# A change to a kernel

A Trainium2 kernel in Tile for eight cores. Each change is traced through the code before it is run; then its result is given, and at the end why.

## The inputs

From the reference program:

~~~python
kernel_name = 'mk_seq_postln_d1_jaxref_r8_d91f28'
~~~

The reference program's inputs, by name, type and shape, before any split over the cores:

~~~text
L0_attn_x: bfloat16 [8, 512, 256]
L0_attn_w_qkv: bfloat16 [256, 768]
L0_attn_w_out: bfloat16 [256, 256]
L0_ffn_gate_w: bfloat16 [16, 256]
L0_ffn_gate_b: bfloat16 [16]
L0_ffn_w1: bfloat16 [16, 176, 256]
L0_ffn_b1: bfloat16 [16, 176]
L0_ffn_w2: bfloat16 [16, 256, 176]
L0_ffn_b2: bfloat16 [16, 256]
L0_ffn_w3: bfloat16 [16, 176, 256]
L0_ffn_b3: bfloat16 [16, 176]
L0_ffn_ws1: bfloat16 [352, 256]
L0_ffn_bs1: bfloat16 [352]
L0_ffn_ws2: bfloat16 [256, 352]
L0_ffn_bs2: bfloat16 [256]
L0_ffn_ws3: bfloat16 [352, 256]
L0_ffn_bs3: bfloat16 [352]
~~~

## The kernel

This version passes the check below.

~~~python
import concourse.bass as bass
import concourse.tile as tile
from concourse import mybir
BF = mybir.dt.bfloat16
F32 = mybir.dt.float32
FH = mybir.dt.float16
AF = mybir.ActivationFunctionType
ALU = mybir.AluOpType
AX = mybir.AxisListType
NT = 25
def input_shard_spec():
    return {"L0_attn_x": (("core_a", "core_b", "hbm"), None, None)}
def kernel(tc, ins, outs):
    nc = tc.nc
    x2 = ins["L0_attn_x"][:, :, :].rearrange("a s d -> (a s) d")
    out = outs[0]
    PE, DVE, ACT, POOL, SP = nc.tensor, nc.vector, nc.scalar, nc.gpsimd, nc.sync
    with tc.sbuf_pool(name="const", bufs=1) as cp, tc.sbuf_pool(name="work", bufs=2) as wk, \
            tc.tile_pool(name="dr", bufs=1, space=bass.MemoryType.DRAM) as dp, \
            tc.psum_pool(name="ps", bufs=1) as ps:
        xT = cp.tile([128, 2, 512], BF, name="xT")
        wq = cp.tile([128, 2, 768], BF, name="wq")
        SP.dma_start_transpose(out=xT[:], in_=x2)
        wqd = ins["L0_attn_w_qkv"][:, :].rearrange("(k p) c -> p k c", p=128)
        ACT.dma_start(out=wq[:, :, 0:512], in_=wqd[:, :, 0:512])
        ACT.dma_start(out=wq[:, :, 512:768], in_=wqd[:, :, 512:768])
        wo = cp.tile([128, 2, 256], BF, name="wo")
        ACT.dma_start(out=wo[:], in_=ins["L0_attn_w_out"][:, :].rearrange("(k p) c -> p k c", p=128))
        bn = cp.tile([128, 128], BF, name="bn")
        b2a = cp.tile([17, 256], BF, name="b2a")
        gb = cp.tile([128, 16], BF, name="gb")
        gwT = cp.tile([128, 2, 16], BF, name="gwT")
        w1T = cp.tile([128, 2, 3168], BF, name="w1T")
        w3T = cp.tile([128, 2, 3168], BF, name="w3T")
        w2T = cp.tile([128, NT, 2, 128], BF, name="w2T")
        w2n = [cp.tile([128, 3200], BF, name=f"w2n{i}") for i in range(2)]
        wz = cp.tile([128, 512], BF, name="wz")
        DVE.memset(wz[:], 0.0)
        wh = cp.tile([128, 240], FH, name="wh")
        DVE.memset(wh[:], 0.0)
        DVE.memset(bn[:], 0.0)
        for dt in range(2):
            DVE.memset(w2n[dt][:, 3168:3200], 0.0)
        SP.dma_start_transpose(out=gwT[:], in_=ins["L0_ffn_gate_w"][:, :])
        SP.dma_start_transpose(out=w1T[:, :, 0:2816], in_=ins["L0_ffn_w1"][:, :, :].rearrange("e h d -> (e h) d"))
        SP.dma_start_transpose(out=w3T[:, :, 0:2816], in_=ins["L0_ffn_w3"][:, :, :].rearrange("e h d -> (e h) d"))
        SP.dma_start_transpose(out=w1T[:, :, 2816:3168], in_=ins["L0_ffn_ws1"][:, :])
        SP.dma_start_transpose(out=w3T[:, :, 2816:3168], in_=ins["L0_ffn_ws3"][:, :])
        for dt in range(2):
            ds = slice(dt * 128, dt * 128 + 128)
            SP.dma_start(out=w2n[dt][:, 2816:3168], in_=ins["L0_ffn_ws2"][ds, :])
            SP.dma_start(out=w2n[dt][:, 0:2816].rearrange("p (e h) -> p e h", e=16),
                         in_=ins["L0_ffn_w2"][:, ds, :].rearrange("e d h -> d e h"))
        for dt in range(2):
            SP.dma_start_transpose(out=w2T[:, :, dt, :], in_=w2n[dt][:])
        pm = cp.tile([128, 2], F32, name="pm")
        pz = cp.tile([128, 4], F32, name="pz")
        POOL.memset(pz[:], 1.0)
        POOL.affine_select(pz[:], pz[:], [[-32, 4]], ALU.is_ge, 0.0, base=0, channel_multiplier=1)
        POOL.affine_select(pz[:], pz[:], [[32, 4]], ALU.is_ge, 0.0, base=15, channel_multiplier=-1)
        POOL.tensor_tensor(pz[:, 0:2], pz[:, 0:2], pz[:, 2:4], op=ALU.add)
        POOL.tensor_tensor(pm[:, 0:1], pz[:, 0:1], pz[:, 1:2], op=ALU.add)
        POOL.tensor_scalar(pm[:, 1:2], pm[:, 0:1], -1.0, 1.0, op0=ALU.mult, op1=ALU.add)
        ident = cp.tile([128, 128], BF, name="ident")
        POOL.memset(ident[:], 1.0)
        POOL.affine_select(ident[:], ident[:], [[1, 128]], ALU.is_equal, 0.0, base=0, channel_multiplier=-1)
        warm = cp.tile([128, 1], F32, name="warm")
        ACT.activation(warm[:], wz[:, 0:1], AF.Exp)
        mhalf = cp.tile([128, 2], F32, name="mhalf")
        POOL.memset(mhalf[:], -0.5)
        for r0, bm, bs in ((0, "L0_ffn_b1", "L0_ffn_bs1"), (32, "L0_ffn_b3", "L0_ffn_bs3")):
            POOL.dma_start(out=bn[r0:r0 + 22, :], in_=ins[bm][:, :].flatten().rearrange("(t p) -> t p", p=128))
            POOL.dma_start(out=bn[r0 + 22:r0 + 24, :], in_=ins[bs][0:256].rearrange("(t p) -> t p", p=128))
            POOL.dma_start(out=bn[r0 + 24:r0 + 25, 0:96], in_=ins[bs][256:352].rearrange("(t p) -> t p", p=96))
        POOL.dma_start(out=gb[:], in_=ins["L0_ffn_gate_b"][:].partition_broadcast(128))
        POOL.dma_start(out=b2a[0:16, :], in_=ins["L0_ffn_b2"][:, :])
        POOL.dma_start(out=b2a[16:17, :], in_=ins["L0_ffn_bs2"][:].rearrange("(o d) -> o d", o=1))
        cmask = cp.tile([128, 128], BF, name="cmask")
        POOL.memset(cmask[:], 0.0)
        POOL.affine_select(cmask[:], cmask[:], [[-1, 128]], ALU.is_ge, -1e30, base=0, channel_multiplier=1)
        idh = cp.tile([128, 128], FH, name="idh")
        idf = cp.tile([128, 128], F32, name="idf")
        id2 = cp.tile([128, 2, 256], BF, name="id2")
        def identities():
            DVE.tensor_scalar(gwT[:], gwT[:], 0.5, None, op0=ALU.mult)
            DVE.memset(id2[:], 0.0)
            DVE.tensor_copy(idh[:], ident[:])
            DVE.tensor_copy(idf[:], ident[:])
            for k in range(2):
                DVE.tensor_copy(id2[:, k, k * 128:k * 128 + 128], ident[:])
        qT = [cp.tile([128, 2, 256], FH, name=f"qT{i}") for i in range(2)]
        kT = [[cp.tile([128, 2, 256], FH, name=f"kT{i}{par}") for i in range(2)] for par in range(2)]
        vaug = cp.tile([128, 4, 16, 17], FH, name="vaug")
        DVE.memset(vaug[:, :, :, 16:17], 1.0)
        chunks = [(0, 2), (2, 1), (3, 1)]
        NC = len(chunks)
        x1T = [cp.tile([128, 2, 128 * k], BF, name=f"x1T{c}") for c, (_, k) in enumerate(chunks)]
        cwT = [cp.tile([17, 128 * k], BF, name=f"cwT{c}") for c, (_, k) in enumerate(chunks)]
        cB = [cp.tile([128, 22, 128 * k], BF, name=f"cB{c}") for c, (_, k) in enumerate(chunks)]
        mine = [cp.tile([128, 256 * k + 2 * (c == 0)], BF, name=f"mine{c}") for c, (_, k) in enumerate(chunks)]
        every = [cp.tile([128, 8, 256 * k + 2 * (c == 0)], BF, name=f"every{c}") for c, (_, k) in enumerate(chunks)]
        bT = cp.tile([128, 64], F32, name="bT")
        ok = cp.tile([128, 4, 16], F32, name="ok")
        ones = cp.tile([128, 1], F32, name="ones")
        POOL.memset(ones[:], 1.0)
        bh = cp.tile([128, 32], F32, name="bh")
        def kk(hf):
            cs = slice(hf * 256, hf * 256 + 256)
            p = ps.tile([128, 2, 256], F32, name="pk", tag="m")
            for mt in range(2):
                for k in range(2):
                    PE.matmul(p[:, mt, :], lhsT=wq[:, k, 256 + mt * 128:256 + mt * 128 + 128], rhs=xT[:, k, cs],
                              start=(k == 0), stop=(k == 1))
            for par in range(2):
                DVE.tensor_scalar(kT[par][hf][:], p[:], pm[:, par:par + 1], None, op0=ALU.mult)
        def qq(hf):
            cs = slice(hf * 256, hf * 256 + 256)
            p = ps.tile([128, 2, 256], F32, name="pq", tag="h", bufs=2)
            for mt in range(2):
                for k in range(2):
                    PE.matmul(p[:, mt, :], lhsT=wq[:, k, mt * 128:mt * 128 + 128], rhs=xT[:, k, cs],
                              start=(k == 0), stop=(k == 1))
            if hf == 0:
                ACT.activation(qT[hf][:], p[:], AF.Copy)
            else:
                DVE.tensor_copy(qT[hf][:], p[:])
        def vv(hf):
            p = ps.tile([128, 2, 256], F32, name="qv", tag="h", bufs=2)
            for s in range(2):
                j = hf * 2 + s
                for k in range(2):
                    PE.matmul(p[:, s, :], lhsT=xT[:, k, j * 128:j * 128 + 128], rhs=wq[:, k, 512:768],
                              start=(k == 0), stop=(k == 1))
            DVE.tensor_copy(vaug[:, hf * 2:hf * 2 + 2, :, 0:16], p[:].rearrange("p s (h d) -> p s h d", d=16))
        def biases():
            bps = ps.tile([128, 64], BF, name="bps", tag="m")
            PE.transpose(bps[:], bn[0:64, :], ident[0:64, 0:64])
            DVE.tensor_copy(bT[:], bps[:])
            DVE.tensor_scalar(bh[:], bps[:, 0:32], 0.5, None, op0=ALU.mult)
        units = []
        for j in range(4):
            nh = (4, 2, 1, 1)[j]
            for a in range(4 // nh):
                for rp in (0, 2):
                    hs = [[8 * mt + 2 * r + par for mt in range(2) for par in range(2)][a * nh:a * nh + nh] for r in (rp, rp + 1)]
                    units.append((j, hs))
        def score(unit, sp):
            j, hs = unit
            w, nh = (j + 1) * 128, len(hs[0])
            st = sp.tile([128, 2, 512], F32, name="st", tag="st", bufs=2)
            for gi in range(nh):
                for i in range(j + 1):
                    for s in range(2):
                        h = hs[s][gi]
                        r = (h % 8) // 2
                        c = gi * w + i * 128
                        PE.matmul(st[:, s, c:c + 128], lhsT=kT[h % 2][i // 2][r * 32:r * 32 + 32, h // 8, (i % 2) * 128:(i % 2) * 128 + 128],
                                  rhs=qT[j // 2][r * 32:r * 32 + 32, h // 8, (j % 2) * 128:(j % 2) * 128 + 128], start=True, stop=True,
                                  tile_position=(r * 32, 0))
            pt = wk.tile([128, 2, 512], FH, name="pt", bufs=4)
            lexp[0] = ACT.activation(pt[:, :, 0:nh * w], st[:, :, 0:nh * w], AF.Exp, scale=0.25)
            dv = pt[:, :, 0:nh * w].rearrange("p s (g w) -> p s g w", g=nh)[:, :, :, j * 128:j * 128 + 128]
            lsel[0] = POOL.affine_select(dv, dv, [[0, 2], [0, nh], [1, 128]], ALU.is_ge, 0.0, base=0, channel_multiplier=-1)
            return pt
        def values(unit, pt, ob, warm, first):
            j, hs = unit
            for i in range(warm):
                PE.matmul(ob[:, 272:512], lhsT=pt[:, 0, 0:128], rhs=wh[:, 0:240], start=(first and i == 0), stop=True, skip_group_check=True)
            o = ob[:, 0:272].rearrange("p (h d) -> p h d", d=17)
            w = (j + 1) * 128
            for s in range(2):
                for gi, h in enumerate(hs[s]):
                    for i in range(j + 1):
                        c = gi * w + i * 128
                        PE.matmul(o[:, h, :], lhsT=pt[:, s, c:c + 128], rhs=vaug[:, i, h, :], start=(i == 0), stop=(i == j))
        def post(j, ob, check=True):
            o = ob[:, 0:272].rearrange("p (h d) -> p h d", d=17)
            if check:
                lo = wk.tile([128, 16], F32, name="lo")
                DVE.tensor_scalar(lo[:], o[:, :, 16], SUM_LO, None, op0=ALU.is_ge)
                DVE.scalar_tensor_tensor(ok[:, j, :], o[:, :, 16], SUM_HI, lo[:], op0=ALU.is_le, op1=ALU.mult)
                if j == 3:
                    okn = wk.tile([128, 1], F32, name="okn")
                    DVE.tensor_reduce(okn[:], ok[:].rearrange("p j h -> p (j h)"), axis=AX.X, op=ALU.add)
                    DVE.tensor_copy(mine[0][:, 512:514], okn[:].to_broadcast([128, 2]))
            rs = wk.tile([128, 16], F32, name="rs")
            DVE.reciprocal(rs[:], o[:, :, 16])
            att = wk.tile([128, 256], FH, name="att")
            DVE.tensor_tensor(att[:].rearrange("p (h d) -> p h d", d=16), o[:, :, 0:16],
                              rs[:].unsqueeze(2).to_broadcast([128, 16, 16]), op=ALU.mult)
            c = max(i for i in range(NC) if chunks[i][0] <= j)
            tt = j - chunks[c][0]
            pt_ = ("m", "h", "m", "m")[j]
            tsl = slice(j * 128, j * 128 + 128)
            csl = slice(tt * 128, tt * 128 + 128)
            ap_ = ps.tile([128, 2, 128], FH, name="ap_", tag=pt_, bufs=1 + (pt_ == "h"))
            for k in range(2):
                PE.transpose(ap_[:, k, :], att[:, k * 128:k * 128 + 128], idh[:])
            attT = wk.tile([128, 2, 128], FH, name="attT")
            DVE.tensor_copy(attT[:], ap_[:])
            r1 = ps.tile([128, 256], F32, name="r1", tag=pt_, bufs=1 + (pt_ == "h"))
            for k in range(2):
                PE.matmul(r1[:], lhsT=xT[:, k, tsl], rhs=id2[:, k, :], start=(k == 0), stop=False)
            for k in range(2):
                PE.matmul(r1[:], lhsT=attT[:, k, :], rhs=wo[:, k, :], start=False, stop=(k == 1))
            st6 = wk.tile([128, 6], F32, name="st6")
            mv = wk.tile([128, 2], F32, name="mv")
            DVE.bn_stats(st6[:], r1[:])
            DVE.bn_aggr(mv[:], st6[:])
            DVE.tensor_scalar(mv[:, 1:2], mv[:, 1:2], 1e-5, None, op0=ALU.add)
            POOL.tensor_tensor(mv[:, 1:2], mv[:, 1:2], mhalf[:, 0:1], op=ALU.pow)
            x1 = wk.tile([128, 256], F32, name="x1")
            DVE.tensor_scalar(x1[:], r1[:], mv[:, 0:1], mv[:, 1:2], op0=ALU.subtract, op1=ALU.mult)
            xp = ps.tile([128, 2, 128], F32, name="xp", tag=pt_, bufs=1 + (pt_ == "h"))
            for k in range(2):
                PE.transpose(xp[:, k, :], x1[:, k * 128:k * 128 + 128], idf[:])
            DVE.tensor_copy(x1T[c][:, :, csl], xp[:])
            xlo = wk.tile([128, 2, 128], BF, name="xlo")
            DVE.tensor_tensor(xlo[:], xp[:], x1T[c][:, :, csl], op=ALU.subtract)
            gs = ps.tile([128, 16], F32, name="gs", tag=pt_, bufs=1 + (pt_ == "h"))
            for k in range(2):
                PE.matmul(gs[:], lhsT=x1T[c][:, k, csl], rhs=gwT[:, k, :], start=(k == 0), stop=False)
            for k in range(2):
                PE.matmul(gs[:], lhsT=xlo[:, k, :], rhs=gwT[:, k, :], start=False, stop=(k == 1))
            gm = wk.tile([128, 1], F32, name="gm")
            DVE.tensor_reduce(gm[:], gs[:], axis=AX.X, op=ALU.max, negate=True)
            pr = wk.tile([128, 16], F32, name="pr")
            sm = wk.tile([128, 1], F32, name="sm")
            th = wk.tile([128, 16], F32, name="th")
            ACT.activation(th[:], gs[:], AF.Tanh, bias=gm[:])
            DVE.tensor_scalar(pr[:], th[:], -1.0, 1.0, op0=ALU.mult, op1=ALU.add)
            DVE.reciprocal(pr[:], pr[:])
            DVE.scalar_tensor_tensor(pr[:], th[:], 1.0, pr[:], op0=ALU.add, op1=ALU.mult, accum_out=sm[:])
            DVE.reciprocal(sm[:], sm[:])
            DVE.tensor_scalar(pr[:], pr[:], sm[:], None, op0=ALU.mult)
            bi = wk.tile([128, 16], F32, name="bi")
            DVE.tensor_tensor(bi[:], pr[:], gb[:], op=ALU.add)
            t8 = wk.tile([128, 8], F32, name="t8")
            DVE.max(out=t8[:], in_=bi[:])
            cw = wk.tile([128, 17], F32, name="cw")
            POOL.memset(cw[:, 16:17], 1.0)
            DVE.scalar_tensor_tensor(cw[:, 0:16], bi[:], t8[:, 5:6], pr[:], op0=ALU.is_ge, op1=ALU.mult)
            cps = ps.tile([17, 128], F32, name="cps", tag=pt_, bufs=1 + (pt_ == "h"))
            PE.transpose(cps[:], cw[:], idf[:])
            DVE.tensor_copy(cwT[c][:, tt * 128:tt * 128 + 128], cps[:])
            if tt == chunks[c][1] - 1:
                spread(c)
        def spread(c):
            W = 128 * chunks[c][1]
            cd = dp.tile([176, W], BF, name=f"cd{c}")
            SP.dma_start(out=cd[:].rearrange("(e m) s -> e m s", m=11),
                         in_=cwT[c][0:16, :].unsqueeze(1).to_broadcast([16, 11, W]))
            for q in range(8):
                SP.dma_start(out=cB[c][q * 16:q * 16 + 16, :, :],
                             in_=cd[:].rearrange("(t q) s -> q t s", q=8)[q].partition_broadcast(16))
        order = [22, 23, 24] + list(range(22))
        ybank = {}
        def up(c, n, h, tanh):
            t = order[n]
            M = 96 if t == 24 else 128
            W = 128 * chunks[c][1]
            for s, wT in ((0, w1T), (1, w3T)):
                for k in range(2):
                    PE.matmul(h[0:M, s, 0:W], lhsT=wT[:, k, t * 128:t * 128 + M], rhs=x1T[c][:, k, :],
                              start=(k == 0), stop=(k == 1))
            g = wk.tile([128, 256], BF, name="g", bufs=14)
            a = wk.tile([128, 256], BF, name="a", bufs=4)
            u = g if t >= 22 else wk.tile([128, 256], BF, name="u", bufs=14)
            if tanh:
                v = wk.tile([128, 256], BF, name="v", bufs=2)
                ACT.activation(a[0:M, 0:W], h[0:M, 0, 0:W], AF.Tanh, bias=bh[0:M, t:t + 1], scale=0.5)
                DVE.tensor_scalar(a[0:M, 0:W], a[0:M, 0:W], 0.5, 0.5, op0=ALU.mult, op1=ALU.add)
                DVE.scalar_tensor_tensor(v[0:M, 0:W], h[0:M, 0, 0:W], bT[0:M, t:t + 1], a[0:M, 0:W], op0=ALU.add, op1=ALU.mult)
                a = v
            else:
                i_act = ACT.activation(a[0:M, 0:W], h[0:M, 0, 0:W], AF.Silu, bias=bT[0:M, t:t + 1])
                if lexp[0] is not None:
                    tc.add_manual_dep(i_act.ins, lexp[0].ins.name, mybir.DependencyInfo(
                        mybir.DependencyClass.NoSync, mybir.DependencyReason.DATA), reason="act table")
                    lexp[0] = None
            DVE.scalar_tensor_tensor(u[0:M, 0:W], h[0:M, 1, 0:W], bT[0:M, 32 + t:33 + t], a[0:M, 0:W], op0=ALU.add, op1=ALU.mult)
            if t < 22:
                (POOL if c > 0 and n % 2 else DVE).tensor_tensor(g[:, 0:W], u[:, 0:W], cB[c][:, t, :], op=ALU.mult)
            return (c, n, t, M, g)
        def down(c, n, t, M, g):
            K = chunks[c][1]
            if n == 0:
                ybank[c] = (ypool[0] if c % 2 == 0 else ps).tile([128, 512], F32, name="y", tag="yo"[c % 2])
            y = ybank[c][:].rearrange("p (t d) -> p t d", t=2)
            if n == 0:
                for tt in range(K):
                    ts = slice(tt * 128, tt * 128 + 128)
                    PE.matmul(y[:, tt, :], lhsT=cwT[c][:, ts], rhs=b2a[:], start=(tt == 0), stop=False, skip_group_check=True)
                    for k in range(2):
                        PE.matmul(y[:, tt, :], lhsT=x1T[c][:, k, ts], rhs=id2[:, k, :], start=False, stop=False,
                                  skip_group_check=True)
            for tt in range(K):
                PE.matmul(y[:, tt, :], lhsT=g[0:M, tt * 128:tt * 128 + 128],
                          rhs=w2T[0:M, t, :, :].rearrange("p a b -> p (a b)"), start=False, stop=(n == NT - 1),
                          skip_group_check=True)
            if n < NT - 1:
                return
            mv = wk.tile([128, 2, 2], F32, name="mvb")
            for tt in range(K):
                st6 = wk.tile([128, 6], F32, name="st6b")
                DVE.bn_stats(st6[:], y[:, tt, :])
                DVE.bn_aggr(mv[:, tt, :], st6[:])
            DVE.tensor_scalar(mv[:, 0:K, 1], mv[:, 0:K, 1], 1e-5, None, op0=ALU.add)
            POOL.tensor_tensor(mv[:, 0:K, 1], mv[:, 0:K, 1], mhalf[:, 0:K], op=ALU.pow)
            for tt in range(K):
                DVE.tensor_scalar(mine[c][:, tt * 256:tt * 256 + 256], y[:, tt, :], mv[:, tt, 0:1], mv[:, tt, 1:2], op0=ALU.subtract, op1=ALU.mult)
        SUM_LO, SUM_HI = 2.0 ** -9, 60000.0
        grp = [list(range(8))]
        def attention_max(j, xp):
            o = ps.tile([128, 512], F32, name="o", tag="o")
            w = (j + 1) * 128
            for h in range(16):
                r, mt = (h % 8) // 2, h // 8
                sn = xp.tile([128, 512], F32, name="sn", tag="sn", bufs=2)
                for i in range(j + 1):
                    PE.matmul(sn[:, i * 128:i * 128 + 128], lhsT=qT[j // 2][r * 32:r * 32 + 32, mt, (j % 2) * 128:(j % 2) * 128 + 128],
                              rhs=kT[h % 2][i // 2][r * 32:r * 32 + 32, mt, (i % 2) * 128:(i % 2) * 128 + 128], start=True, stop=(i < j),
                              tile_position=(r * 32, 0))
                PE.matmul(sn[:, j * 128:w], lhsT=ident[:], rhs=cmask[:], start=False, stop=True)
                nm = wk.tile([128, 1], F32, name="nm")
                DVE.tensor_reduce(nm[:], sn[:, 0:w], axis=AX.X, op=ALU.max, negate=True)
                DVE.tensor_scalar(nm[:], nm[:], 0.25, None, op0=ALU.mult)
                pt = wk.tile([128, 2, 512], FH, name="pt", bufs=4)
                ACT.activation(pt[:, 0, 0:w], sn[:, 0:w], AF.Exp, scale=0.25, bias=nm[:])
                tp = xp.tile([128, 512], FH, name="tp", tag="tp")
                for i in range(j + 1):
                    PE.transpose(tp[:, i * 128:i * 128 + 128], pt[:, 0, i * 128:i * 128 + 128], idh[:])
                DVE.tensor_copy(pt[:, 1, 0:w], tp[:, 0:w])
                for i in range(j + 1):
                    PE.matmul(o[:, h * 17:h * 17 + 17], lhsT=pt[:, 1, i * 128:i * 128 + 128], rhs=vaug[:, i, h, :],
                              start=(i == 0), stop=(i == j))
            return o
        def redo_with_max():
            with tc.psum_pool(name="xp", bufs=1) as xp:
                for j in range(4):
                    post(j, attention_max(j, xp), check=False)
                lexp[0] = None
                ypool[0] = xp
                for c in range(NC):
                    for n in range(NT):
                        down(*up(c, n, ps.tile([128, 2, 256], F32, name="h", tag="h", bufs=2), False))
                    send(c)
        def send(c):
            with tc.collective(replica_groups=grp, shared_outs=[every[c][:]], sems=1) as cc:
                (recv,) = cc.sems
                inc = cc.remote_dma_broadcast_einops(every[c][:], mine[c][:], remote_sem=recv,
                                                     repeat="R p f -> S p R f")
                cc.wait_inc(recv, inc, acquire=[every[c][:]])
            t0, K = chunks[c]
            for tt in range(K):
                for e, r in ((SP, 0), (ACT if c == NC - 1 else SP, 4)):
                    e.dma_start(out=out[r:r + 4, (t0 + tt) * 128:(t0 + tt) * 128 + 128, :].rearrange("r p d -> p r d"),
                                in_=every[c][:, r:r + 4, tt * 256:tt * 256 + 256])
        lsel, lexp, ypool = [None], [None], [None]
        pend, o, gq = [], None, []
        todo = [(c, n) for c in range(NC) for n in range(NT)]
        UP0, TANH, WARM, POSTP = 14, 8, 2, 200
        def flush(warm=0):
            nonlocal o
            unit, pt = pend.pop(0)
            first = o is None
            if first:
                o = ps.tile([128, 512], F32, name="o", tag="o")
            values(unit, pt, o, warm, first)
            if not pend or pend[0][0][0] != unit[0]:
                with tc.high_priority(offset=POSTP):
                    post(unit[0], o)
                o = None
        sp_order = tc.manual_schedule(engines={mybir.EngineType.SP})
        sp_order.__enter__()
        with tc.psum_pool(name="sp", bufs=1) as sp:
            with tc.manual_schedule(engines={mybir.EngineType.PE, mybir.EngineType.DVE}):
                wp = ps.tile([128, 512], F32, name="wp", tag="o")
                for _ in range(7):
                    PE.matmul(wp[:], lhsT=wz[:, 0:128], rhs=wz[:], start=True, stop=True)
                kk(0)
                qq(0)
                vv(0)
                for n in range(2):
                    pend.append((units[n], score(units[n], sp)))
                kk(1)
                qq(1)
                pend.append((units[2], score(units[2], sp)))
                flush(WARM)
                vv(1)
            identities()
            for n, unit in enumerate(units):
                if n < 3:
                    continue
                pend.append((unit, score(unit, sp)))
                if n == 6:
                    biases()
                if len(pend) > 2:
                    flush(WARM if n < UP0 else 0)
                if n >= UP0 and n - UP0 < TANH:
                    c, m = todo.pop(0)
                    gq.append(up(c, m, ps.tile([128, 2, 256], F32, name="h", tag="h", bufs=2), True))
        while pend:
            flush()
        tc.hold_ready_signals(grp, lsel[0].ins)
        with tc.psum_pool(name="hp", bufs=1) as hp:
            i = 0
            ypool[0] = hp
            while todo:
                c, m = todo.pop(0)
                if i % 5 < 3:
                    h = hp.tile([128, 2, 256], F32, name="h2", tag="h2", bufs=3)
                else:
                    h = ps.tile([128, 2, 256], F32, name="h", tag="h", bufs=2)
                gq.append(up(c, m, h, c == 0 and m < TANH))
                i += 1
                for _ in range(2):
                    if len(gq) > 3:
                        q = gq.pop(0)
                        down(*q)
                        if q[1] == NT - 1:
                            send(q[0])
            for q in gq:
                down(*q)
            send(NC - 1)
            nok = wk.tile([128, 1], F32, name="nok")
            DVE.tensor_reduce(nok[:], every[0][:, :, 512], axis=AX.X, op=ALU.add)
            tot = ps.tile([1, 1], F32, name="tot", tag="m")
            PE.matmul(tot[:], lhsT=nok[:], rhs=ones[:], start=True, stop=True)
            toti = cp.tile([1, 1], mybir.dt.int32, name="toti")
            DVE.tensor_copy(toti[:], tot[:])
        good = nc.values_load(toti[0:1, 0:1], min_val=0, max_val=65536)
        with tc.If(good < 65536):
            redo_with_max()
        sp_order.__exit__(None, None, None)
~~~

## The check

Each version is built for the chip and then run in the instruction-level simulator with its race detector on. The run must end, and the outputs must be finite and agree with the reference within bounds. A version can fail by a data race, a semaphore race, a deadlock, NaN or inf, wrong values, a read of memory that it has not written, or a refusal by the build. The simulator fills memory that was never written with NaN and refuses most reads of bytes that still belong to an earlier tile. Tile gives a tile its slot at its first write; tiles of one tag take their slots in the order in which the code first writes them, while other ready work may be reordered; a deadlock over slots is found when the kernel is built.

## Change 1, to the kernel above

~~~diff
--- before.py
+++ after.py
@@ -133,7 +133,7 @@
                               start=(k == 0), stop=(k == 1))
             DVE.tensor_copy(vaug[:, hf * 2:hf * 2 + 2, :, 0:16], p[:].rearrange("p s (h d) -> p s h d", d=16))
         def biases():
-            bps = ps.tile([128, 64], BF, name="bps", tag="m")
+            bps = ps.tile([128, 64], BF, name="bps", tag="h", bufs=2)
             PE.transpose(bps[:], bn[0:64, :], ident[0:64, 0:64])
             DVE.tensor_copy(bT[:], bps[:])
             DVE.tensor_scalar(bh[:], bps[:, 0:32], 0.5, None, op0=ALU.mult)
@@ -158,7 +158,7 @@
                                   rhs=qT[j // 2][r * 32:r * 32 + 32, h // 8, (j % 2) * 128:(j % 2) * 128 + 128], start=True, stop=True,
                                   tile_position=(r * 32, 0))
             pt = wk.tile([128, 2, 512], FH, name="pt", bufs=4)
-            lexp[0] = ACT.activation(pt[:, :, 0:nh * w], st[:, :, 0:nh * w], AF.Exp, scale=0.25)
+            ACT.activation(pt[:, :, 0:nh * w], st[:, :, 0:nh * w], AF.Exp, scale=0.25)
             dv = pt[:, :, 0:nh * w].rearrange("p s (g w) -> p s g w", g=nh)[:, :, :, j * 128:j * 128 + 128]
             lsel[0] = POOL.affine_select(dv, dv, [[0, 2], [0, nh], [1, 128]], ALU.is_ge, 0.0, base=0, channel_multiplier=-1)
             return pt
@@ -188,9 +188,10 @@
             att = wk.tile([128, 256], FH, name="att")
             DVE.tensor_tensor(att[:].rearrange("p (h d) -> p h d", d=16), o[:, :, 0:16],
                               rs[:].unsqueeze(2).to_broadcast([128, 16, 16]), op=ALU.mult)
+            yield
             c = max(i for i in range(NC) if chunks[i][0] <= j)
             tt = j - chunks[c][0]
-            pt_ = ("m", "h", "m", "m")[j]
+            pt_ = ("m", "h", "m", "o")[j]
             tsl = slice(j * 128, j * 128 + 128)
             csl = slice(tt * 128, tt * 128 + 128)
             ap_ = ps.tile([128, 2, 128], FH, name="ap_", tag=pt_, bufs=1 + (pt_ == "h"))
@@ -198,6 +199,7 @@
                 PE.transpose(ap_[:, k, :], att[:, k * 128:k * 128 + 128], idh[:])
             attT = wk.tile([128, 2, 128], FH, name="attT")
             DVE.tensor_copy(attT[:], ap_[:])
+            yield
             r1 = ps.tile([128, 256], F32, name="r1", tag=pt_, bufs=1 + (pt_ == "h"))
             for k in range(2):
                 PE.matmul(r1[:], lhsT=xT[:, k, tsl], rhs=id2[:, k, :], start=(k == 0), stop=False)
@@ -209,14 +211,18 @@
             DVE.bn_aggr(mv[:], st6[:])
             DVE.tensor_scalar(mv[:, 1:2], mv[:, 1:2], 1e-5, None, op0=ALU.add)
             POOL.tensor_tensor(mv[:, 1:2], mv[:, 1:2], mhalf[:, 0:1], op=ALU.pow)
+            yield
+            yield
             x1 = wk.tile([128, 256], F32, name="x1")
             DVE.tensor_scalar(x1[:], r1[:], mv[:, 0:1], mv[:, 1:2], op0=ALU.subtract, op1=ALU.mult)
+            yield
             xp = ps.tile([128, 2, 128], F32, name="xp", tag=pt_, bufs=1 + (pt_ == "h"))
             for k in range(2):
                 PE.transpose(xp[:, k, :], x1[:, k * 128:k * 128 + 128], idf[:])
             DVE.tensor_copy(x1T[c][:, :, csl], xp[:])
             xlo = wk.tile([128, 2, 128], BF, name="xlo")
             DVE.tensor_tensor(xlo[:], xp[:], x1T[c][:, :, csl], op=ALU.subtract)
+            yield
             gs = ps.tile([128, 16], F32, name="gs", tag=pt_, bufs=1 + (pt_ == "h"))
             for k in range(2):
                 PE.matmul(gs[:], lhsT=x1T[c][:, k, csl], rhs=gwT[:, k, :], start=(k == 0), stop=False)
@@ -228,6 +234,8 @@
             sm = wk.tile([128, 1], F32, name="sm")
             th = wk.tile([128, 16], F32, name="th")
             ACT.activation(th[:], gs[:], AF.Tanh, bias=gm[:])
+            yield
+            yield
             DVE.tensor_scalar(pr[:], th[:], -1.0, 1.0, op0=ALU.mult, op1=ALU.add)
             DVE.reciprocal(pr[:], pr[:])
             DVE.scalar_tensor_tensor(pr[:], th[:], 1.0, pr[:], op0=ALU.add, op1=ALU.mult, accum_out=sm[:])
@@ -240,6 +248,7 @@
             cw = wk.tile([128, 17], F32, name="cw")
             POOL.memset(cw[:, 16:17], 1.0)
             DVE.scalar_tensor_tensor(cw[:, 0:16], bi[:], t8[:, 5:6], pr[:], op0=ALU.is_ge, op1=ALU.mult)
+            yield
             cps = ps.tile([17, 128], F32, name="cps", tag=pt_, bufs=1 + (pt_ == "h"))
             PE.transpose(cps[:], cw[:], idf[:])
             DVE.tensor_copy(cwT[c][:, tt * 128:tt * 128 + 128], cps[:])
@@ -263,24 +272,26 @@
                 for k in range(2):
                     PE.matmul(h[0:M, s, 0:W], lhsT=wT[:, k, t * 128:t * 128 + M], rhs=x1T[c][:, k, :],
                               start=(k == 0), stop=(k == 1))
-            g = wk.tile([128, 256], BF, name="g", bufs=14)
             a = wk.tile([128, 256], BF, name="a", bufs=4)
-            u = g if t >= 22 else wk.tile([128, 256], BF, name="u", bufs=14)
+            if tanh:
+                ACT.activation(a[0:M, 0:W], h[0:M, 0, 0:W], AF.Tanh, bias=bh[0:M, t:t + 1], scale=0.5)
+            else:
+                ACT.activation(a[0:M, 0:W], h[0:M, 0, 0:W], AF.Silu, bias=bT[0:M, t:t + 1])
+            return (c, n, t, M, W, h, a, tanh)
+        def gate(c, n, t, M, W, h, a, tanh):
             if tanh:
                 v = wk.tile([128, 256], BF, name="v", bufs=2)
-                ACT.activation(a[0:M, 0:W], h[0:M, 0, 0:W], AF.Tanh, bias=bh[0:M, t:t + 1], scale=0.5)
                 DVE.tensor_scalar(a[0:M, 0:W], a[0:M, 0:W], 0.5, 0.5, op0=ALU.mult, op1=ALU.add)
                 DVE.scalar_tensor_tensor(v[0:M, 0:W], h[0:M, 0, 0:W], bT[0:M, t:t + 1], a[0:M, 0:W], op0=ALU.add, op1=ALU.mult)
                 a = v
-            else:
-                i_act = ACT.activation(a[0:M, 0:W], h[0:M, 0, 0:W], AF.Silu, bias=bT[0:M, t:t + 1])
-                if lexp[0] is not None:
-                    tc.add_manual_dep(i_act.ins, lexp[0].ins.name, mybir.DependencyInfo(
-                        mybir.DependencyClass.NoSync, mybir.DependencyReason.DATA), reason="act table")
-                    lexp[0] = None
+            u = wk.tile([128, 256], BF, name="u", bufs=26)
             DVE.scalar_tensor_tensor(u[0:M, 0:W], h[0:M, 1, 0:W], bT[0:M, 32 + t:33 + t], a[0:M, 0:W], op0=ALU.add, op1=ALU.mult)
-            if t < 22:
-                (POOL if c > 0 and n % 2 else DVE).tensor_tensor(g[:, 0:W], u[:, 0:W], cB[c][:, t, :], op=ALU.mult)
+            return (c, n, t, M, W, u)
+        def route(c, n, t, M, W, u):
+            if t >= 22:
+                return (c, n, t, M, u)
+            g = wk.tile([128, 256], BF, name="g", bufs=8)
+            (POOL if c > 0 and n % 2 else DVE).tensor_tensor(g[:, 0:W], u[:, 0:W], cB[c][:, t, :], op=ALU.mult)
             return (c, n, t, M, g)
         def down(c, n, t, M, g):
             K = chunks[c][1]
@@ -298,8 +309,9 @@
                 PE.matmul(y[:, tt, :], lhsT=g[0:M, tt * 128:tt * 128 + 128],
                           rhs=w2T[0:M, t, :, :].rearrange("p a b -> p (a b)"), start=False, stop=(n == NT - 1),
                           skip_group_check=True)
-            if n < NT - 1:
-                return
+        def finish(c):
+            K = chunks[c][1]
+            y = ybank[c][:].rearrange("p (t d) -> p t d", t=2)
             mv = wk.tile([128, 2, 2], F32, name="mvb")
             for tt in range(K):
                 st6 = wk.tile([128, 6], F32, name="st6b")
@@ -307,8 +319,11 @@
                 DVE.bn_aggr(mv[:, tt, :], st6[:])
             DVE.tensor_scalar(mv[:, 0:K, 1], mv[:, 0:K, 1], 1e-5, None, op0=ALU.add)
             POOL.tensor_tensor(mv[:, 0:K, 1], mv[:, 0:K, 1], mhalf[:, 0:K], op=ALU.pow)
+            yield
+            yield
             for tt in range(K):
                 DVE.tensor_scalar(mine[c][:, tt * 256:tt * 256 + 256], y[:, tt, :], mv[:, tt, 0:1], mv[:, tt, 1:2], op0=ALU.subtract, op1=ALU.mult)
+            send(c)
         SUM_LO, SUM_HI = 2.0 ** -9, 60000.0
         grp = [list(range(8))]
         def attention_max(j, xp):
@@ -338,13 +353,14 @@
         def redo_with_max():
             with tc.psum_pool(name="xp", bufs=1) as xp:
                 for j in range(4):
-                    post(j, attention_max(j, xp), check=False)
-                lexp[0] = None
+                    for _ in post(j, attention_max(j, xp), check=False):
+                        pass
                 ypool[0] = xp
                 for c in range(NC):
                     for n in range(NT):
-                        down(*up(c, n, ps.tile([128, 2, 256], F32, name="h", tag="h", bufs=2), False))
-                    send(c)
+                        down(*route(*gate(*up(c, n, ps.tile([128, 2, 256], F32, name="h", tag="h", bufs=2), False))))
+                    for _ in finish(c):
+                        pass
         def send(c):
             with tc.collective(replica_groups=grp, shared_outs=[every[c][:]], sems=1) as cc:
                 (recv,) = cc.sems
@@ -356,10 +372,16 @@
                 for e, r in ((SP, 0), (ACT if c == NC - 1 else SP, 4)):
                     e.dma_start(out=out[r:r + 4, (t0 + tt) * 128:(t0 + tt) * 128 + 128, :].rearrange("r p d -> p r d"),
                                 in_=every[c][:, r:r + 4, tt * 256:tt * 256 + 256])
-        lsel, lexp, ypool = [None], [None], [None]
-        pend, o, gq = [], None, []
+        lsel, ypool = [None], [None]
+        pend, o, live = [], None, []
         todo = [(c, n) for c in range(NC) for n in range(NT)]
-        UP0, TANH, WARM, POSTP = 14, 8, 2, 200
+        UP0, WARM, D0 = 14, 3, 12
+        toGate, toRoute, toDown = [], [], []
+        EN = mybir.EngineType
+        def pump():
+            for g in list(live):
+                if next(g, 0) == 0:
+                    live.remove(g)
         def flush(warm=0):
             nonlocal o
             unit, pt = pend.pop(0)
@@ -368,61 +390,69 @@
                 o = ps.tile([128, 512], F32, name="o", tag="o")
             values(unit, pt, o, warm, first)
             if not pend or pend[0][0][0] != unit[0]:
-                with tc.high_priority(offset=POSTP):
-                    post(unit[0], o)
+                live.append(post(unit[0], o))
                 o = None
-        sp_order = tc.manual_schedule(engines={mybir.EngineType.SP})
+        def do_down():
+            q = toDown.pop(0)
+            down(*q)
+            if q[1] == NT - 1:
+                live.append(finish(q[0]))
+        sp_order = tc.manual_schedule(engines={EN.SP, EN.PE, EN.DVE, EN.Activation})
         sp_order.__enter__()
         with tc.psum_pool(name="sp", bufs=1) as sp:
-            with tc.manual_schedule(engines={mybir.EngineType.PE, mybir.EngineType.DVE}):
-                wp = ps.tile([128, 512], F32, name="wp", tag="o")
-                for _ in range(7):
-                    PE.matmul(wp[:], lhsT=wz[:, 0:128], rhs=wz[:], start=True, stop=True)
-                kk(0)
-                qq(0)
-                vv(0)
-                for n in range(2):
-                    pend.append((units[n], score(units[n], sp)))
-                kk(1)
-                qq(1)
-                pend.append((units[2], score(units[2], sp)))
-                flush(WARM)
-                vv(1)
-            identities()
-            for n, unit in enumerate(units):
-                if n < 3:
-                    continue
-                pend.append((unit, score(unit, sp)))
+            wp = ps.tile([128, 512], F32, name="wp", tag="o")
+            for _ in range(7):
+                PE.matmul(wp[:], lhsT=wz[:, 0:128], rhs=wz[:], start=True, stop=True)
+            kk(0)
+            qq(0)
+            vv(0)
+            for n in range(2):
+                pend.append((units[n], score(units[n], sp)))
+            kk(1)
+            qq(1)
+            vv(1)
+            for n in range(2, len(units)):
+                pump()
+                if toGate:
+                    toRoute.append(gate(*toGate.pop(0)))
+                pend.append((units[n], score(units[n], sp)))
+                flush(WARM if n < UP0 else 0)
+                if n == 3:
+                    identities()
                 if n == 6:
                     biases()
-                if len(pend) > 2:
-                    flush(WARM if n < UP0 else 0)
-                if n >= UP0 and n - UP0 < TANH:
+                if n >= UP0:
                     c, m = todo.pop(0)
-                    gq.append(up(c, m, ps.tile([128, 2, 256], F32, name="h", tag="h", bufs=2), True))
+                    toGate.append(up(c, m, ps.tile([128, 2, 256], F32, name="h", tag="h", bufs=2), True))
         while pend:
             flush()
         tc.hold_ready_signals(grp, lsel[0].ins)
         with tc.psum_pool(name="hp", bufs=1) as hp:
-            i = 0
             ypool[0] = hp
-            while todo:
-                c, m = todo.pop(0)
-                if i % 5 < 3:
-                    h = hp.tile([128, 2, 256], F32, name="h2", tag="h2", bufs=3)
+            k = 0
+            while todo or toRoute or toDown or live:
+                pump()
+                while toGate:
+                    toRoute.append(gate(*toGate.pop(0)))
+                if todo:
+                    c, m = todo.pop(0)
+                    if k % 5 < 3:
+                        h = hp.tile([128, 2, 256], F32, name="h2", tag="h2", bufs=3)
+                    else:
+                        h = ps.tile([128, 2, 256], F32, name="h", tag="h", bufs=2)
+                    ctx = up(c, m, h, False)
+                    new = gate(*ctx)
                 else:
-                    h = ps.tile([128, 2, 256], F32, name="h", tag="h", bufs=2)
-                gq.append(up(c, m, h, c == 0 and m < TANH))
-                i += 1
-                for _ in range(2):
-                    if len(gq) > 3:
-                        q = gq.pop(0)
-                        down(*q)
-                        if q[1] == NT - 1:
-                            send(q[0])
-            for q in gq:
-                down(*q)
-            send(NC - 1)
+                    new = None
+                if k >= D0 or not todo:
+                    for _ in range(3):
+                        if toRoute:
+                            toDown.append(route(*toRoute.pop(0)))
+                        if len(toDown) > 2 or not todo and toDown:
+                            do_down()
+                if new:
+                    toRoute.append(new)
+                k += 1
             nok = wk.tile([128, 1], F32, name="nok")
             DVE.tensor_reduce(nok[:], every[0][:, :, 512], axis=AX.X, op=ALU.add)
             tot = ps.tile([1, 1], F32, name="tot", tag="m")
~~~

### Trace

**Step 1. The hunks, in order.**
- `biases`: `bps` moves from PSUM tag `m` to `h` (2 slots).
- `score`: the record `lexp[0]` goes.
- `post`: becomes a generator with nine `yield`s; j=3 moves from tag `m` to `o`.
- `up`: split into `up`, `gate` and `route`; `u` 14→26 slots, `g` 14→8; for t>=22, `u` itself goes to `down`.
- `down`: its tail becomes the generator `finish`, which ends in `send(c)`.
- `redo_with_max`: exhausts the generators.
- Driver: `pump`, `live` and the queues are new; PE, DVE and Activation join SP in the manual schedule to the end; `WARM` 2→3; routing starts at `D0 = 12`.

**Step 2. Python mechanics.** `next(g, 0) == 0`: a bare `yield` gives None, and None == 0 is false; exhaustion gives 0 and removes the generator. `post(unit[0], o)` binds its tile at creation, so the later `o = None` does no harm. The tuples match: `up` returns eight values for `gate`'s eight parameters, `gate` six for `route`, `route` five for `down`. No use of `lexp`, `gq`, `TANH` or `POSTP` remains.

**Step 3. Unit timetable.** `units` has 2, 4, 8 and 8 entries for j=0..3: indices 0-1, 2-5, 6-13, 14-21. Two are pending before the loop; each trip n=2..21 appends unit n and flushes unit n-2. Thus post(0) is appended at n=3, post(1) at n=7, post(2) at n=15. Units 20 and 21 are flushed after the loop, and post(3) is appended there. A post has ten segments, 4 and 8 empty. post(0) runs n=4..13, post(1) n=8..17, post(2) n=16..21 then k=0..3, post(3) k=0..9.

**Step 4. Is an `o` tile replaced before its post has read it?** The tag has one slot, and four engines now keep code order, so a first write placed ahead of the old tile's last reader would be a cycle. The new j=1 `o` is written by the flush at n=4, after `pump()` of that trip ran segment 1, whose `att` multiply is the last read of the old `o`. The same holds at n=8 and n=16. For j=3, segment 1 runs at k=0 and `ap_` takes tag `o` at k=1. Then `r1` at k=2 is last read by `x1` at k=4, `xp` comes at k=5, `gs` at k=6, `cps` at k=9. `tag="yo"[c % 2]` also gives the y of chunk 1 tag `o`; its first `down` comes after 25 earlier ones starting at k=12, past k=9. No cycle here.

**Step 5. Tag `m`.** kk(0) and kk(1), then post(0) at n=5..13, post(2) from n=17 (`ap_`), `r1` n=18, read by `x1` n=20, `xp` n=21, `gs` k=0, `cps` k=3, and `tot` last before the fallback. They never overlap.

**Step 6. Tag `h`, two slots, used by `qq` and `vv` before the loop, then shared by `bps`, post(1) and `up`.** `bps` is written and read at n=6. post(1) places `ap_` n=9, `r1` n=10 (read n=12), `xp` n=13, `gs` n=14. Then h0 at n=14, gated at n=15 before h1 is written; h1 gated at n=16 before h2. At n=17 `pump` writes `cps` while h2 is ungated: live tiles are h2 and `cps`, exactly two. `cps` is copied out in the same segment, h2 is gated next, then h3 is written. The tail leaves h7 in `toGate`; k=0 gates it before any new `h`. In the later loop every `up` is gated at once. Two slots suffice.

**Step 7. PSUM space.** `ps` has m 1, h 2, o 1: four banks. `sp` has two `st` of two banks each: eight in all. `hp` has `h2` 3 and `y` 1; `xp` has `sn` 2, `tp` 1, `y` 1. Both reach eight, the number of banks.

**Step 8. Do `u`, `g` and the two-slot work tiles run out?** `toRoute` holds 8 entries after k=0's leftover gate, and k=0..11 add 12: 20. At k=12 the new gate makes 21 live `u`. Three routes pass on n=0,1,2 (t=22,23,24) unmultiplied, and one `down` follows. At k=13, 18 queued plus 2 in `toDown` plus 1 gives 21. The peak stays below 26. `toDown` holds at most 3, so 8 `g` suffice. `a` has four slots and at most two live. For `mv`, `pr`, `cw` and the others, posts 0 and 1, 1 and 2, or 2 and 3 overlap, never three; the `mv` of post(2), written at n=18, follows post(0)'s last read at n=8. `pt` peaks at 3 of 4.

**Step 9. Is each operand written before its first read?** `identities()` runs at n=3; `idh` is first read at n=5, `id2` at n=6, `gwT` at n=10. `biases` runs at n=6; `bh` is read at n=14. x1T[0] is complete at n=13 (post(1) segment 6), and `up` starts at n=14. `spread(0)` runs at n=17, and the first `route` that multiplies is at k=13. `up(1, 0)` is todo entry 25, at k=17; x1T[1] was written at n=21 of the earlier loop. `up(2, 0)` is at k=42; x1T[2] came at k=5, cB[2] at k=9. `okn` reads all of `ok` at k=0, after post(2) wrote its row at n=16, and mine[0] columns 512:514 are filled before `send(0)`, past k=20.

**Step 10. `finish` and `send`.** Can y be overwritten between `finish`'s yields? y0 and y2 share `hp` tag `y`, but y2's first `down` is 25 downs after the last of chunk 0, while `finish(0)` needs three pumps; at most three downs fit in a trip, so at least eight trips pass. The final loop's condition includes `live`, so `finish(2)` and its send run. When `todo` ends, `not todo and toDown` drains the rest.

**Step 11. Accumulation.** WARM=3 adds one matmul to columns 272:512, with `start` only on the first of a tile. The Trainium skill's PSUM page says a first matmul clears the bits of the whole bank; each head's group in `o` ends before the next starts, and nothing reads the warm columns. At n=16, j=3 starts with warm 0; each head has its own start. In y only tt=0 starts, before anything accumulates.

**Step 12. Engines and order.** `up`'s Silu or Tanh still reads `h` on ScalarE; GpSimd's `route` operands `u`, `cB`, `g` are in SBUF. The removed `lexp` edge was NoSync, for table loads; Activation code order now replaces it. The ScalarE page says table loads are put before every activation that needs one, so mixing Tanh with Silu costs time only. POOL stays free, yet each dependence points forward in code order, so a linear order exists. In the fallback each post and finish is exhausted before the next begins.

**Step 13. SBUF.** `u` adds 6144 bytes, `g` returns 3072; the constants total about 115 KiB and the work pool about 35, far below 208.

**Step 14. Weighing.** No fault was found. The riskiest new access is `cps` at n=17 in tag `h` with h2 ungated; it is closed by `toRoute.append(gate(*toGate.pop(0)))` having released h1 at n=16. What remains open is how the builder treats a manual schedule of four engines across `tc.If` and the collectives, which the printed lines do not show. The forecast is a pass.

Verdict before the run: it passes the check (chance of passing: 84 in 100).

### Result

The version passed the check.

## Why change 1 passed

A near version deadlocked:

~~~text
concourse.bass_interp.DeadlockException: Deadlock detected!
Tile cw_1018 (needed by I-1019, InstMemset from kernel.py::249) is waiting for a slot of tag 'cw' (without tag= or offset=, a tile's tag is its name) of pool 'work' (bufs=2); all of that tag's slots are held by cw_571, cw_698.
Tile bps_418 (needed by I-419, InstMatmult from kernel.py::137) is waiting for a slot of tag 'm' of pool 'ps' (bufs=1); all of that tag's slots are held by r1_386.
If the tiles on a line above must be live at the same time, raise bufs= for their tag or give some of them another tag.
[cut]
~~~

From that version to this one:

~~~diff
--- before.py
+++ after.py
@@ -134,5 +134,5 @@
             DVE.tensor_copy(vaug[:, hf * 2:hf * 2 + 2, :, 0:16], p[:].rearrange("p s (h d) -> p s h d", d=16))
         def biases():
-            bps = ps.tile([128, 64], BF, name="bps", tag="m")
+            bps = ps.tile([128, 64], BF, name="bps", tag="h", bufs=2)
             PE.transpose(bps[:], bn[0:64, :], ident[0:64, 0:64])
             DVE.tensor_copy(bT[:], bps[:])
@@ -192,5 +192,5 @@
             c = max(i for i in range(NC) if chunks[i][0] <= j)
             tt = j - chunks[c][0]
-            pt_ = ("m", "h", "m", "m")[j]
+            pt_ = ("m", "h", "m", "o")[j]
             tsl = slice(j * 128, j * 128 + 128)
             csl = slice(tt * 128, tt * 128 + 128)
~~~

The change cuts `post` into ten segments, run one per `pump()`, while PE, DVE and Activation keep code order to the end. In a tag with one slot, a tile's slot must therefore be freed by readers that wait neither for the next tile of its tag nor, by code order on their engine, behind work that needs that next tile. That rule comes from the statement on slots and from the message.

Tag `m` has one slot and is where this most easily breaks. post(0) places `r1` at n=6 and reads it last in `x1` at n=8. `biases()` also runs at n=6, after that pump. In the near version `bps` was in `m`: the message has bps_418 waiting for a slot held by r1_386. `x1` follows the bias copies on DVE, so neither could advance. `tag="h", bufs=2` keeps this right, since `h` is free at n=6. The `cw_1018` line is likely a consequence: the earlier posts never release cw_571 and cw_698.

The second hunk closes a like cycle, read from the code, that the printed part of the cut message does not show (not run alone): with j=3 in `m`, its `r1` at k=2 would be held until `x1` at k=4, while post(2) needs `m` for `cps` at k=3. `("m", "h", "m", "o")` separates them.

In the kernel before the change both lines stood safely because each `post` was written whole, without yields.

On a chip. No chip run of this version is shown, and a pass in the simulator leaves that open.

The trace in hindsight. The forecast was right. Steps 3 to 6 decided it: the timetable puts `bps` at n=6 in the free tag `h`, keeps post(0), post(2) and `tot` apart in `m`, and gives j=3 the dead `o` slot. Step 14 named `cps` at n=17 as riskiest; that count is correct, but the near run broke at `bps`, which step 6 passed over in one clause.

Step 10 is false by one in "25 downs after the last of chunk 0": chunk 1's 25 downs lie between, so y2's first is the 26th; the conclusion holds.

The open doubt about the four-engine manual schedule across `tc.If` and the collectives is settled for the build. Whether the run entered the `redo_with_max` arm is not shown.

To carry over. When a routine is split into interleaved segments under a fixed engine order, list for each single-slot tag the first write and last read of every tile by trip, one-off users such as `bps` included, and check that no tile's first write falls before the previous tile's last read.
